# A change to a kernel

A Trainium2 kernel in raw Bass. Each change is traced through the code before it is run; then its result is given, and at the end why.

## The inputs

From the reference program:

~~~python
kernel_name = 'mk_audio_tower_d1_tok_audfeat256_r4_fd8a9b'
~~~

The reference program's inputs, by name, type and shape:

~~~text
x: float32 [4, 750, 64]
L0_tok_W_qry: float32 [64, 64]
L0_tok_W_key: float32 [64, 64]
L0_tok_v: float32 [64]
L0_tok_b: float32 [64]
L0_attn_ln1_g: float32 [64]
L0_attn_ln1_b: float32 [64]
L0_attn_qkv_w: float32 [64, 192]
L0_attn_qkv_b: float32 [192]
L0_attn_bias_table: float32 [1023]
L0_attn_scale: float32 []
L0_attn_proj_w: float32 [64, 64]
L0_attn_proj_b: float32 [64]
L0_attn_ln2_g: float32 [64]
L0_attn_ln2_b: float32 [64]
L0_ffn_gate_w: float32 [64, 8]
L0_ffn_gate_b: float32 [8]
L0_ffn_W1: float32 [8, 64, 128]
L0_ffn_b1: float32 [8, 128]
L0_ffn_W2: float32 [8, 128, 64]
L0_ffn_b2: float32 [8, 64]
~~~

## The kernel

This version passes the check below. Parts that the changes do not touch are left out, as marked.

~~~python
from contextlib import ExitStack
import concourse.bass as bass
from concourse import mybir
ALU = mybir.AluOpType
ACT = mybir.ActivationFunctionType
AX = mybir.AxisListType
F32 = mybir.dt.float32
F32R = mybir.dt.float32r
B, L, C = 4, 750, 64
WIN = 9
NW = L - WIN + 1
P = 14 * WIN
NT = -(-NW // P)
NP = NT * P
HALF = NP // 2
TAIL = WIN - 1
GROUPS = NP // WIN + 1
TW = GROUPS * WIN
QKW = 776
H, E = 128, 8
EPS = 1e-5
BIG = 3.0e38
TABLE = 1023
EDGE = 96
NE = P - EDGE
LO = 32
RC = 3
MH = NW // 2
LEAD = 2 * NW - 2 - (TABLE - 1)
ZW = (NT - 1) * P + NW
GROUPS_T = P // WIN + 1
EXT = ZW + P
def at_least(eng, sem, value):
    if isinstance(value, int) and value <= 0:
        return
    eng.wait_ge(sem, value)
def by_slot(*batches):
    slots = {}
    for b, parts in enumerate(batches):
        for part, slot in enumerate(parts):
            slots.setdefault(slot, []).append((b, part))
    return slots
def audio_tower(nc, xrow, xcol, w_qry, w_key, tok_v, tok_b, ln1_g, ln1_b, qkv_w, qkv_b, rtable, scale,
                proj_w, proj_b, ln2_g, ln2_b, gate_w, gate_b, w1, b1, w2, b2, out):
    with ExitStack() as ctx:
        def sb(name, shape, dt=F32):
            return ctx.enter_context(nc.sbuf_tensor(name, shape, dt))
        def sem(name):
            return ctx.enter_context(nc.semaphore(name))
        ps = ctx.enter_context(nc.psum_tensor("ps", [128, 8, 512], F32))
        table_ext = nc.dram_tensor("table_ext", (EXT,), F32)
        def f32(t):
            return t.bitcast(F32)
# ... lines 54 to 76 left out
        gate_h, gate_l = sb("gate_h", [128, E], F32R), sb("gate_l", [128, E], F32R)
        gateb = sb("gateb", [P, 1, E])
# ... lines 79 to 120 left out
        pick_f = sc[0:LO + E, :, :].rearrange("p a m -> p (a m)")[:, 0:E * H].rearrange("p (e h) -> p e h", e=E)
        nS = hS
        flat = "p a r n -> p (a r n)"
        ts_f, th_f, tl_f = ts.ap().rearrange(flat), th.ap().rearrange(flat), tl.ap().rearrange(flat)
        cwS = tl_f[0:LO + E, 0:B * NP]
        qH = th_f[:, 0:B * NP].rearrange("p (b n) -> p b n", b=B)
        qL = [(tl_f if b < 2 else th_f)[:, (B + b % 2) * NP:(B + b % 2 + 1) * NP] for b in range(B)]
        RG, RH = 5, 6
        ge = ts_f[:, 0:RG * HALF].rearrange("p (k n) -> p k n", k=RG)
# ... lines 130 to 134 left out
        HI_DVE = (2, 5)
        x_in = [sem("x_in0"), sem("x_in1")]
        xrow_in, tokw_in, attw_in, ffnw_in = sem("xrow_in"), sem("tokw_in"), sem("attw_in"), sem("ffnw_in")
        ext_out, hankel_in, stored = sem("ext_out"), sem("hankel_in"), sem("stored")
        pad_set, blank_set, ident_set, const_set, edge_set, mask_step, b2_blank = (
            sem("pad_set"), sem("blank_set"), sem("ident_set"), sem("const_set"), sem("edge_set"),
            sem("mask_step"), sem("b2_blank"))
        prep_dve, prep_mm, prep_act, prep_pool = sem("prep_dve"), sem("prep_mm"), sem("prep_act"), sem("prep_pool")
        qk_mm, k_ev, q_ev = sem("qk_mm"), sem("k_ev"), sem("q_ev")
        sum_dve, sum_pool, tanh_h, tanh_f, tl_dve, tl_pool, f_mm = (
            sem("sum_dve"), sem("sum_pool"), sem("tanh_h"), sem("tanh_f"), sem("tl_dve"), sem("tl_pool"),
            sem("f_mm"))
        smax_chain, shifted, wexp, aw_done = sem("smax_chain"), sem("shifted"), sem("wexp"), sem("aw_done")
        f_copied, fT_mm, h0_off, s2_pow, s3_pow, s2_done, v9_blank = (
            sem("f_copied"), sem("fT_mm"), sem("h0_off"), sem("s2_pow"), sem("s3_pow"), sem("s2_done"),
            sem("v9_blank"))
        n1_even, n1_odd = sem("n1_even"), sem("n1_odd")
        awT_mm, awT_ev, tok_mm, ln1_chain, h0_out, ln1_var, ln1_pow, n1_done = (
            sem("awT_mm"), sem("awT_ev"), sem("tok_mm"), sem("ln1_chain"), sem("h0_out"), sem("ln1_var"),
            sem("ln1_pow"), sem("n1_done"))
        hT_mm, hS_h, hS_l, k_mm, kS_h, kS_l, v_mm, v_h, v_l = (
            sem("hT_mm"), sem("hS_h"), sem("hS_l"), sem("k_mm"), sem("kS_h"), sem("kS_l"), sem("v_mm"),
            sem("v_h"), sem("v_l"))
        q_mm, q_h, q_l, s_mm, s_max, p_done = (sem("q_mm"), sem("q_h"), sem("q_l"), sem("s_mm"),
                                               sem("s_max"), sem("p_done"))
        pT_mm, pT_hi, pT_lo, pv_mm = sem("pT_mm"), sem("pT_hi"), sem("pT_lo"), sem("pv_mm")
        rinv_done, o_read, o_bias, var2, h1_done, var3, n3_done = (
            sem("rinv_done"), sem("o_read"), sem("o_bias"), sem("var2"), sem("h1_done"), sem("var3"),
            sem("n3_done"))
        pool_chain, post_dve, post_mm, nS_h, nS_l, lg_shift, lg_exp, cw_done, cw_h, cw_l, base_done = (
            sem("pool_chain"), sem("post_dve"), sem("post_mm"), sem("nS_h"), sem("nS_l"), sem("lg_shift"),
            sem("lg_exp"), sem("cw_done"), sem("cw_h"), sem("cw_l"), sem("base_done"))
        up_mm, cb_mm, gelu_done, gw_done, gh_act, gh_dve, gl_pool, gl_dve, down_mm = (
            sem("up_mm"), sem("cb_mm"), sem("gelu_done"), sem("gw_done"), sem("gh_act"), sem("gh_dve"),
            sem("gl_pool"), sem("gl_dve"), sem("down_mm"))
        y_copied, yT_mm, y_add, y_sum = sem("y_copied"), sem("yT_mm"), sem("y_add"), sem("y_sum")
        TOKW, ATTW, FFNW = 8 * 16, 12 * 16, 13 * 16
        REST = L - (NT - 1) * P
        KCH = 2 * (WIN // RC)
        KC = 2 * B * E
        block = ctx.enter_context(nc.Block())
        S0 = B * NT
        def x(*slots):
            return tuple(S0 + n for n in slots)
        PE_POST = by_slot((14, 15, 16, 21, 22, 23), x(0, 1, 2, 9, 10, 11), x(14, 15, 17, 25, 26, 28),
                          x(30, 32, 34, 42, 43, 45))
        ACT_POST = by_slot((14, 15, 17, 21, 22), x(1, 2, 4, 10, 11), x(15, 16, 19, 26, 27),
                           x(31, 33, 36, 43, 44, 12, 13, 14, 25, 26, 27))
        DVE_POST = by_slot((7, 7, 7, 8, 8, 11, 11, 12, 12, 12, 15, 16, 17, 17, 17) + (18,) * 4 + (19,) * 4 + (20,) * 4
                           + (21,) * 4 + (22, 23, 23),
                           (13, 13, 13, 14, 14, 17, 17, 17, 18, 18) + x(1, 2, 3, 3, 3, 4, 4, 5, 5, 5, 6, 6, 6, 7, 7, 7,
                                                                       8, 8, 8, 9, 9, 10, 11, 12),
                           (20, 20, 20, 21, 21) + x(0, 0, 1, 1, 1, 15, 16, 18, 18, 18, 19, 20, 20, 20, 21, 21, 21,
                                                            22, 22, 22, 23, 23, 24, 24, 25, 25, 26, 27, 29),
                           x(5, 6, 7, 8, 9, 19, 20, 20, 21, 21, 31, 33, 35, 35, 35, 36, 37, 37, 37, 38, 38, 38,
                             39, 39, 39, 40, 40, 41, 41, 42, 42, 43, 44, 46))
        POOL_POST = by_slot((), (), (0, 0, 0, 0) + x(2, 2, 4, 6), x(1, 10, 10, 16, 23))
        def halves(bank, rows=128):
            return ps[0:rows, bank:bank + 2, 0:HALF]
        def cols(t):
            return t.rearrange("p (h n) -> p h n", h=2)
        def n_dve(k):
            return k // E * len(HI_DVE) + sum(e < k % E for e in HI_DVE)
        @block.sync
        def _(sp):
            def col(t):
                return t.rearrange("(c a) -> c a", a=1)
            sp.wait_ge(pad_set, 1)
            sp.dma_start(xT[:, 0, 0:L], xcol[0]).then_inc(x_in[0], 16)
            sp.wait_ge(blank_set, 1)
            for hf in range(2):
                rows = slice(C * hf, C * hf + C)
# ... lines 207 to 231 left out
            sp.dma_start(table_ext.ap()[LEAD + TABLE:EXT], rtable[0:rest]).then_inc(ext_out, 16)
            for dst, src, n in ((projb, proj_b, C), (g2b, ln2_g, C), (b2b, ln2_b, C), (gateb, gate_b, E)):
                sp.dma_start(dst[:, 0, :], bass.AP(src.tensor, 0, [[0, P], [1, n]])).then_inc(ffnw_in, 16)
            sp.wait_ge(ext_out, 48)
# ... lines 236 to 251 left out
        def add_window(eng, k, r):
            j, res = k // (WIN // RC), RC * (k % (WIN // RC)) + r
            q = qbuf[:, j, res:res + TW].rearrange("p (g i) -> p g i", i=WIN)
            key = kbuf[:, j, res:res + TW].rearrange("p (g i) -> p g i", i=WIN)[:, :, 0:1]
            return eng.tensor_tensor(ts[:, k % 2, r, :].rearrange("p (g i) -> p g i", i=WIN), q,
                                     key.to_broadcast([128, GROUPS, WIN]), ALU.add)
        def low_part(eng, k, r):
            return eng.tensor_tensor(tl[:, k % 2, r, 0:TW], ts[:, k % 2, r, :], f32(th[:, k % 2, r, 0:TW]),
                                     ALU.subtract)
        RP = RC - 1
        @block.gpsimd
        def _(pool):
# ... lines 264 to 268 left out
            nc.gpsimd.memset(pick_f, 0.0).then_inc(mask_step, 1)
            pool.wait_ge(mask_step, 3)
            nc.gpsimd.affine_select(out=ident[:, :], in_=ident[:, :], compare_op=ALU.not_equal, fill=1.0, base=0,
                                    pattern=[[-1, 128]], channel_multiplier=1).then_inc(ident_set, 1)
# ... lines 273 to 275 left out
            nc.gpsimd.affine_select(out=pick_f, in_=pick_f, compare_op=ALU.not_equal, fill=1.0, base=0,
                                    pattern=[[-1, E], [0, H]], channel_multiplier=1).then_inc(mask_step, 1)
            pool.wait_ge(mask_step, 4)
            nc.gpsimd.affine_select(out=bandf, in_=bandf, compare_op=ALU.is_ge, fill=0.0, base=TAIL,
                                    pattern=[[-1, GROUPS_T * WIN]], channel_multiplier=1)
# ... lines 281 to 284 left out
            nc.gpsimd.memset(half_neg[:, :], -0.5).then_inc(const_set, 1)
            pool.wait_ge(mask_step, 5)
            nc.gpsimd.tensor_copy(picker[:, :, :], pick_f).then_inc(prep_pool, 1)
            for k in range(KCH + 1):
                if k < KCH:
                    j = k // (WIN // RC)
                    pool.wait_ge(k_ev, j + 1)
                    pool.wait_ge(q_ev, j + 1)
                    if k >= 2:
                        pool.wait_ge(tl_dve, RP * (k - 1))
                        pool.wait_ge(tl_pool, k - 1)
                    add_window(nc.gpsimd, k, RP).then_inc(sum_pool, 1)
                if k >= 1:
                    pool.wait_ge(tanh_f, k)
                    pool.wait_ge(tanh_h, k)
                    at_least(pool, f_mm, k - 2)
                    low_part(nc.gpsimd, k - 1, RP).then_inc(tl_pool, 1)
            def split(hi, lo, src, after=None):
                nc.gpsimd.tensor_copy(hi, src).then_inc(prep_pool, 1)
                n[0] += 1
                pool.wait_ge(prep_pool, n[0])
                nc.gpsimd.tensor_tensor(lo, src, f32(hi), ALU.subtract)
            n = [1]
            pool.wait_ge(const_set, 1)
            for j in range(2):
                pool.wait_ge(ln1_var, j + 1)
                nc.gpsimd.tensor_tensor(ln[:, 5, :], ln[:, 4, :], half_neg[:, :], ALU.pow).then_inc(ln1_pow, 1)
                pool.wait_ge(ln1_pow, 2 * j + 1)
                nc.gpsimd.tensor_tensor(ln[:, 6, :], ln[:, 0, :], ln[:, 5, :], ALU.mult).then_inc(ln1_pow, 1)
                if j == 0:
                    pool.wait_ge(ffnw_in, FFNW)
                    split(gate_h[:, :], gate_l[:, :], gatew[:, :])
                    split(b2_h[:, :], b2_l[:, :], b2s[:, :])
                    split(w2_hl[:, :, 0, :], w2_hl[:, :, 1, :], w2s[:, :, :])
            for half in (slice(0, E // 2), slice(E // 2, E)):
                split(w1_h[:, half, :], w1_l[:, half, :], w1s[:, half, :])
            nc.gpsimd.memset(f32(cwS[:, :]), 0.0).then_inc(prep_pool, 1)
            pool.wait_ge(n1_even, 2)
            pool.wait_ge(n1_odd, 2)
            for b in range(B):
                nc.gpsimd.tensor_tensor(h0[:, b, :, :], h0[:, b, :, :], b2b[:, :, :].to_broadcast([P, NT, C]),
                                        ALU.add).then_inc(h0_off, 1)
            pool.wait_ge(h0_off, B)
            links = [0]
            def link(ins):
                links[0] += 1
                ins.then_inc(pool_chain, 1)
                pool.wait_ge(pool_chain, links[0])
            def post(b, part):
                def wide(t):
                    return t[:, :, :].to_broadcast([P, NT, C])
                def rows(t):
                    return t.unsqueeze(2).to_broadcast([P, NT, C])
                o = ob[:, b % 2, :, :]
                once, again = n3[b][:, :, 0, :], n3[b][:, :, 1, :]
                if part == 0:
                    pool.wait_ge(o_read, 2 * b + 2)
                    link(nc.gpsimd.tensor_tensor(o, o, ol[:, b % 2, :, :], ALU.add))
                    nc.gpsimd.tensor_tensor(o, o, wide(projb), ALU.add).then_inc(o_bias, 1)
                if part == 1:
                    pool.wait_ge(var2, b + 1)
                    link(nc.gpsimd.tensor_tensor(ln2[:, 5, :], ln2[:, 4, :], half_neg[:, 0:NT], ALU.pow))
                    nc.gpsimd.tensor_tensor(ln2[:, 6, :], ln2[:, 0, :], ln2[:, 5, :], ALU.mult).then_inc(s2_pow, 1)
                if part == 2 and b < B - 1:
                    pool.wait_ge(s2_pow, b + 1)
                    link(nc.gpsimd.tensor_tensor(o, o, rows(ln2[:, 5, :]), ALU.mult))
                    link(nc.gpsimd.tensor_tensor(o, o, rows(ln2[:, 6, :]), ALU.add))
                if part == 3:
                    if b == B - 1:
                        pool.wait_ge(s2_done, 1)
                    link(nc.gpsimd.tensor_tensor(o, o, wide(g2b), ALU.mult))
                    nc.gpsimd.tensor_tensor(h1[:, b, :, :], o, h0[:, b, :, :], ALU.add).then_inc(h1_done, 1)
                if part == 4:
                    pool.wait_ge(var3, b + 1)
                    link(nc.gpsimd.tensor_tensor(ln3[:, 5, :], ln3[:, 4, :], half_neg[:, 0:NT], ALU.pow))
                    nc.gpsimd.tensor_tensor(ln3[:, 6, :], ln3[:, 0, :], ln3[:, 5, :], ALU.mult).then_inc(s3_pow, 1)
                if part == 5:
                    pool.wait_ge(s3_pow, b + 1)
                    at_least(pool, post_mm, 6 * (b - 2) + 2)
                    link(nc.gpsimd.tensor_tensor(once, h1[:, b, :, :], rows(ln3[:, 5, :]), ALU.mult))
                if part == 6:
                    link(nc.gpsimd.tensor_tensor(once, once, rows(ln3[:, 6, :]), ALU.add))
                if part == 7:
                    nc.gpsimd.tensor_copy(again, once).then_inc(n3_done, 1)
            for b, parts in ((0, (0, 1, 2, 3)), (1, (0,)), (0, (4, 5, 6, 7)), (1, (1, 2, 3)), (2, (0,)),
                             (1, (4, 5, 6, 7)), (2, (1, 2, 3))):
                for part in parts:
                    post(b, part)
            for k in range(KC):
                for b, part in POOL_POST.get(S0 + k, ()):
                    post(b, part)
                if k < KC and k % E not in HI_DVE:
                    pool.wait_ge(gh_act, k + 1 - n_dve(k + 1))
                    at_least(pool, down_mm, k - RH + 1)
                    nc.gpsimd.tensor_tensor(gl[:, k % RH, :], gw[:, k % RG, :], f32(gh[:, k % RH, :]),
                                            ALU.subtract).then_inc(gl_pool, 1)
        @block.vector
        def _(dve):
# ... lines 383 to 396 left out
            v_high, v_low = (bass.AP(v9, 2 * n, [[4 * WIN * WIN, 128], [4 * WIN + 4, WIN], [1, 2]]) for n in range(2))
            nc.vector.tensor_copy(v_high, v2[:, :].unsqueeze(1).to_broadcast(nine)).then_inc(prep_dve, 1)
            dve.wait_ge(prep_dve, 1)
            nc.vector.tensor_tensor(v_low, v2[:, :].unsqueeze(1).to_broadcast(nine), f32(v_high),
                                    ALU.subtract).then_inc(prep_dve, 1)
            def queries(j):
                dve.wait_ge(qk_mm, j + 1)
                nc.vector.tensor_scalar(cols(qbuf[:, j, 4:4 + NP]), halves(6), tokb[:, 0:1], None,
                                        ALU.add).then_inc(q_ev, 1)
            def weights():
                dve.wait_ge(attw_in, ATTW)
                w = wqkv[:, 0:2 * C].rearrange("p (n c) -> p n c", n=2).unsqueeze(2).to_broadcast([128, 2, 2, C])
                nc.vector.tensor_scalar(wqk[:, :, :, :], w, gcol[:, 0:1], None, ALU.mult).then_inc(prep_dve, 1)
                dve.wait_ge(prep_dve, 3)
                flat_w = wqk[:, :, :, :].rearrange("p n d c -> p n (d c)")
                nc.vector.tensor_copy(wqk_h[:, :, :], flat_w).then_inc(prep_dve, 1)
                dve.wait_ge(prep_dve, 4)
                nc.vector.tensor_tensor(wqk_l[:, :, :], flat_w, f32(wqk_h[:, :, :]),
                                        ALU.subtract).then_inc(prep_dve, 1)
            def weights_out():
                dve.wait_ge(prep_mm, 3)
                dve.wait_ge(prep_act, 1)
                nc.vector.tensor_tensor(qkc[:, :], ps[:, 6, 0:2], qkb[:, :], ALU.add).then_inc(prep_dve, 1)
                nc.vector.tensor_tensor(tvc[:, :], ps[0:C, 6, 2:3], bvc[:, :], ALU.add).then_inc(prep_dve, 1)
            def values_folded():
                dve.wait_ge(prep_mm, 4)
                dve.wait_ge(ffnw_in, FFNW)
                nc.vector.tensor_scalar(wvp[:, :], ps[:, 6, 128:128 + C], gcol[:, 0:1], scalec[:, 0:1], ALU.mult,
                                        ALU.mult).then_inc(prep_dve, 1)
                dve.wait_ge(prep_dve, 8)
                nc.vector.tensor_copy(wvp_h[:, :], wvp[:, :]).then_inc(prep_dve, 1)
                dve.wait_ge(prep_dve, 9)
                nc.vector.tensor_tensor(wvp_l[:, :], wvp[:, :], f32(wvp_h[:, :]), ALU.subtract).then_inc(prep_dve, 1)
                nc.vector.scalar_tensor_tensor(out=projb[:, 0, :], in0=ps[0:P, 6, 256:256 + C],
                                               scalar=scalec[0:P, 0:1], in1=projb[:, 0, :], op0=ALU.mult,
                                               op1=ALU.add).then_inc(prep_dve, 1)
            def window_softmax(j):
                f = ps[0:P, 4 + j, 0:NT * WIN * 4].rearrange("p (i r l h) -> p i r l h", r=WIN, l=2, h=2)
# ... lines 435 to 445 left out
            def window_weights(j):
# ... lines 447 to 451 left out
                for h in range(2):
# ... lines 453 to 456 left out
                    ins.then_inc(aw_done, 1)
                nc.vector.tensor_reduce(mx[:, j, :], es[:, j, :, :], AX.X, ALU.add).then_inc(smax_chain, 1)
                dve.wait_ge(smax_chain, 4 * j + 3)
                nc.vector.reciprocal(rs[:, j, :], mx[:, j, :]).then_inc(smax_chain, 1)
# ... lines 461 to 509 left out
            def ln1_link(ins):
                lc[0] += 1
                ins.then_inc(ln1_chain, 1)
                dve.wait_ge(ln1_chain, lc[0])
# ... lines 514 to 527 left out
            def row_split(b):
                t = 4 + 2 * (b % 2)
                dve.wait_ge(hS_h, b + 1)
                nc.vector.tensor_tensor(cols(hS[C:128, b, :]), ps[C:128, t:t + 2, 0:HALF], cols(f32(hS[C:128, b, :])),
                                        ALU.subtract).then_inc(hS_l, 1)
            def first_splits(b):
                dve.wait_ge(kS_h, b + 1)
                nc.vector.scalar_tensor_tensor(out=cols(kS[C:128, b, :]), in0=ps[C:128, 2:4, 0:HALF],
                                               scalar=qkc[C:128, 1:2], in1=cols(f32(kS[C:128, b, :])),
                                               op0=ALU.add, op1=ALU.subtract).then_inc(kS_l, 1)
                dve.wait_ge(q_h, b + 1)
                nc.vector.scalar_tensor_tensor(out=cols(qL[b]), in0=halves(0), scalar=qkc[:, 0:1],
# ... lines 540 to 544 left out
            def normalize(b):
                j = b // 2
                dve.wait_ge(ln1_pow, 2 * j + 2)
                at_least(dve, hT_mm, b - 1)
                for i in range(NT):
                    ins = nc.vector.tensor_scalar(n1[:, 0, i, :, :], h0[:, b, i, :].unsqueeze(1).to_broadcast([P, 2, C]),
                                                  ln[:, 5, i:i + 1], ln[:, 6, i:i + 1], ALU.mult, ALU.add)
                ins.then_inc(n1_even, 1)
# ... lines 553 to 567 left out
            def scores(n):
                i = n % NT
                dve.wait_ge(s_mm, n + 1)
                at_least(dve, p_done, n - 1)
                bias = bass.AP(hankel, P * i + NW - 1, [[ZW, P], [-MH, 2], [-1, MH]])
                s = bass.AP(ps, 2 * (i % 2) * 512, [[8 * 512, P], [513, 2], [1, MH]])
                nc.vector.tensor_tensor_reduce(
                    out=sc[:, i % 2, :].rearrange("p (h m) -> p h m", h=2), in0=s, in1=bias, scale=-1.0, scalar=BIG,
                    op0=ALU.add, op1=ALU.min, accum_out=nmax[:, i % 2:i % 2 + 1]).then_inc(s_max, 1)
            def probs_low(n):
                i = n
                at_least(dve, pv_mm, n - 1)
                for h in range(2):
                    dve.wait_ge(pT_hi, 2 * n + h + 1)
                    c = slice(HALF * h, HALF * h + HALF)
                    nc.vector.tensor_tensor(pT_l[:, i % 2, c], ps[0:P, 4 + h, 0:HALF], f32(pT_h[:, i % 2, c]),
                                            ALU.subtract).then_inc(pT_lo, 1)
            def attention_out(n):
# ... lines 586 to 592 left out
                o = ps[0:P, 6, 0:3 * 2 * C].rearrange("p (i l c) -> p i l c", l=2, c=C)
                r = rinv[:, tiles].unsqueeze(2).to_broadcast([P, 3, C])
                nc.vector.tensor_tensor(ob[:, b % 2, tiles, :], o[:, :, 0, :], r, ALU.mult)
                nc.vector.tensor_tensor(ol[:, b % 2, tiles, :], o[:, :, 1, :], r, ALU.mult).then_inc(o_read, 1)
            links = [0]
            def post(b, part):
                def link(ins):
                    links[0] += 1
                    return ins.then_inc(post_dve, 1)
                def wide(t):
                    return t.unsqueeze(2).to_broadcast([P, NT, E])
                lg, eq, p, s1, s2 = (pt[:, n, :, :] for n in range(5))
                top, total, inv, first = (pm[:, n, :] for n in range(4))
                rk = rank[:, :].unsqueeze(1).to_broadcast([P, NT, E])
                def pick(step, src, sel):
                    if step == 0:
                        link(nc.vector.tensor_reduce(top, src, AX.X, ALU.max))
                    if step == 1:
                        link(nc.vector.tensor_tensor(eq, src, wide(top), ALU.is_equal))
                    if step == 2:
                        link(nc.vector.tensor_tensor(eq, eq, rk, ALU.mult))
                    if step == 3:
                        link(nc.vector.tensor_reduce(first, eq, AX.X, ALU.max))
                    if step == 4:
                        link(nc.vector.tensor_tensor(sel, eq, wide(first), ALU.is_equal))
                at_least(dve, post_dve, links[0])
                if part < 5:
                    if part == 0:
                        dve.wait_ge(o_bias, b + 1)
                    ins = row_moments(part, link, ob[:, b % 2, :, :], st2, ln2, 1.0 / C, EPS)
                    if part == 4:
                        ins.then_inc(var2, 1)
                elif part < 10:
                    if part == 5:
                        dve.wait_ge(h1_done, b + 1)
                    ins = row_moments(part - 5, link, h1[:, b, :, :], st3, ln3, 1.0 / C, EPS)
                    if part == 9:
                        ins.then_inc(var3, 1)
                elif part < 12:
                    h = part - 10
                    dve.wait_ge(nS_h, 2 * b + h + 1)
                    c = slice(HALF * h, HALF * h + HALF)
                    nc.vector.tensor_tensor(nS[C:128, b, c], ps[C:128, 7, 0:HALF], f32(nS[C:128, b, c]),
                                            ALU.subtract).then_inc(nS_l, 1)
                elif part == 12:
                    dve.wait_ge(post_mm, 6 * b + 3)
                    link(nc.vector.tensor_tensor(lg, ps[0:P, 7, 0:NT * E].rearrange("p (i e) -> p i e", e=E),
                                                 gateb[:, :, :].to_broadcast([P, NT, E]), ALU.add))
                elif part == 13:
                    link(nc.vector.tensor_reduce(top, lg, AX.X, ALU.max))
                elif part == 14:
                    nc.vector.tensor_tensor(lg, lg, wide(top), ALU.subtract).then_inc(lg_shift, 1)
                elif part == 15:
                    dve.wait_ge(lg_exp, b + 1)
                    link(nc.vector.tensor_reduce(total, lg, AX.X, ALU.add))
                elif part == 16:
                    link(nc.vector.reciprocal(inv, total))
                elif part == 17:
                    link(nc.vector.tensor_tensor(p, lg, wide(inv), ALU.mult))
                elif part < 23:
                    pick(part - 18, p, s1)
                elif part == 23:
                    link(nc.vector.scalar_tensor_tensor(out=lg, in0=s1, scalar=-2.0, in1=p, op0=ALU.mult, op1=ALU.add))
                elif part < 29:
                    pick(part - 24, lg, s2)
                elif part == 29:
                    link(nc.vector.tensor_tensor(s1, s1, s2, ALU.add))
                elif part == 30:
                    nc.vector.tensor_tensor(cws[:, :, :], s1, p, ALU.mult).then_inc(cw_done, 1)
                elif part < 33:
                    h = part - 31
                    dve.wait_ge(cw_h, 2 * b + h + 1)
                    c = slice(NP * b + HALF * h, NP * b + HALF * h + HALF)
                    nc.vector.tensor_tensor(cwS[LO:LO + E, c], ps[0:E, 7, 0:HALF], f32(cwS[0:E, c]),
                                            ALU.subtract).then_inc(cw_l, 1)
                else:
                    dve.wait_ge(post_mm, 6 * b + 6)
                    nc.vector.tensor_tensor(h1[:, b, :, :], ps[0:P, 7, 0:NT * C].rearrange("p (i c) -> p i c", c=C),
                                            h1[:, b, :, :], ALU.add).then_inc(base_done, 1)
            scores(0)
            scores(1)
            for n in range(B * NT):
                if n >= 3 and n % 3 == 0:
                    attention_out(n // 3 - 1)
                probs_low(n)
                if n + 2 < B * NT:
                    scores(n + 2)
                for b, part in DVE_POST.get(n, ()):
                    post(b, part)
            attention_out(2 * B - 1)
            def y_down(n):
                b, hf = n // 2, n % 2
                tiles = slice(3 * hf, 3 * hf + 3)
                dve.wait_ge(yT_mm, n + 1)
                y = ps[0:P, 6, 0:3 * 128].rearrange("p (t l c) -> p t l c", l=2, c=C)
                nc.vector.tensor_tensor(yo[:, b, tiles, :], y[:, :, 0, :], h1[:, b, tiles, :], ALU.add).then_inc(y_add, 1)
                dve.wait_ge(y_add, n + 1)
                nc.vector.tensor_tensor(yo[:, b, tiles, :], y[:, :, 1, :], yo[:, b, tiles, :], ALU.add).then_inc(y_sum, 1)
            for k in range(KC + 1):
                for b, part in DVE_POST.get(S0 + k, ()):
                    post(b, part)
                if k < KC:
                    dve.wait_ge(gelu_done, k + 1)
                    dve.wait_ge(cb_mm, k + 1)
                    at_least(dve, gl_pool, k - RG + 1 - n_dve(k - RG + 1) if k >= RG else 0)
                    nc.vector.tensor_tensor(gw[:, k % RG, :], ge[:, k % RG, :], ps[:, 2 + k % 2, 0:HALF],
                                            ALU.mult).then_inc(gw_done, 1)
# ... lines 700 to 711 left out
        def y_up(act, n):
            act.wait_ge(down_mm, E * (n + 1))
            at_least(act, yT_mm, n - 1)
            nc.scalar.activation(ysb[:, n % 2, :], ps[:, 4 + n % 2, 0:HALF], ACT.Copy).then_inc(y_copied, 1)
        @block.scalar
        def _(act):
            def keys(j):
                act.wait_ge(qk_mm, j + 1)
                if j == 0:
                    act.wait_ge(edge_set, 1)
                nc.scalar.activation(cols(kbuf[:, j, 0:NP]), halves(4), ACT.Copy).then_inc(k_ev, 1)
            def tanhs(k):
                act.wait_ge(sum_dve, RP * (k + 1))
                act.wait_ge(sum_pool, k + 1)
                at_least(act, f_mm, k - 1)
                nc.scalar.activation(th[:, k % 2, :, 0:TW], ts[:, k % 2, :, :], ACT.Tanh).then_inc(tanh_h, 1)
                nc.scalar.activation(ts[:, k % 2, :, :], ts[:, k % 2, :, :], ACT.Tanh).then_inc(tanh_f, 1)
            def window_exp(j):
                act.wait_ge(shifted, j + 1)
                nc.scalar.activation(es[:, j, :, :], es[:, j, :, :], ACT.Exp).then_inc(wexp, 1)
            def scores_out(j):
                act.wait_ge(f_mm, (j + 1) * (WIN // RC))
                at_least(act, fT_mm, j)
                nc.scalar.activation(cols(frow[:, :]), halves(2 * j, 4 * WIN), ACT.Copy).then_inc(f_copied, 1)
# ... lines 736 to 747 left out
            def weights_up(b):
                act.wait_ge(awT_mm, b + 1)
                at_least(act, tok_mm, b - 1)
                t, n = 6 - 4 * (b % 2), b % 2
                nc.scalar.activation(awT[:, n, :, :].rearrange("p (h i) n -> p h (i n)", h=2), halves(t, P), ACT.Copy)
                nc.scalar.activation(awE[:, n, 0:4, EDGE:P], ps[0:TAIL, t, HALF:HALF + 4 * NE]
                                     .rearrange("p (i n) -> p i n", n=NE), ACT.Copy)
                nc.scalar.activation(awE[:, n, 4, EDGE:P], ps[0:TAIL, t + 1, HALF:HALF + NE],
                                     ACT.Copy).then_inc(awT_ev, 1)
            def normalize(b):
                j, hf = b // 2, b % 2
                act.wait_ge(ln1_pow, 2 * j + 2)
                at_least(act, hT_mm, b - 1)
                for i in range(NT):
                    n = NT * hf + i
                    ins = nc.scalar.activation(n1[:, hf, i, :, :], h0[:, b, i, :].unsqueeze(1).to_broadcast([P, 2, C]),
                                               ACT.Identity, bias=ln[:, 6, n:n + 1], scale=ln[:, 5, n:n + 1])
                ins.then_inc(n1_odd, 1)
            def row_high(b):
                act.wait_ge(hT_mm, b + 1)
                nc.scalar.activation(cols(hS[:, b, :]), halves(4 + 2 * (b % 2)), ACT.Copy).then_inc(hS_h, 1)
            def high_parts(b):
                act.wait_ge(k_mm, b + 1)
                nc.scalar.activation(cols(kS[:, b, :]), halves(2), ACT.Identity, bias=qkc[:, 1:2]).then_inc(kS_h, 1)
                act.wait_ge(q_mm, b + 1)
                nc.scalar.activation(cols(qH[:, b, :]), halves(0), ACT.Identity, bias=qkc[:, 0:1]).then_inc(q_h, 1)
                act.wait_ge(v_mm, b + 1)
                nc.scalar.activation(v_hl[:, b, :, 0, :], ps[0:P, 4 + 2 * (b % 2), 0:NT * C]
                                     .rearrange("p (i c) -> p i c", c=C), ACT.Copy).then_inc(v_h, 1)
# ... lines 777 to 793 left out
            def probs(n):
                b, i = n // NT, n % NT
                act.wait_ge(s_max, n + 1)
                at_least(act, pT_mm, 2 * (n - 1))
                if i % 3 == 0:
                    at_least(act, rinv_done, 2 * (b - 1) + i // 3 + 1)
                nc.scalar.activation(pr[:, i % 2, 0:NW], sc[:, i % 2, :], ACT.Exp, bias=nmax[:, i % 2:i % 2 + 1],
                                     scale=-1.0, accum_out=rsum[:, i:i + 1]).then_inc(p_done, 1)
            def probs_high(n):
                i = n
                at_least(act, pv_mm, n - 1)
                for h in range(2):
                    act.wait_ge(pT_mm, 2 * n + h + 1)
                    nc.scalar.activation(pT_h[:, i % 2, HALF * h:HALF * h + HALF], ps[0:P, 4 + h, 0:HALF],
                                         ACT.Copy).then_inc(pT_hi, 1)
            def post(b, part):
                if 5 <= part < 8:
                    act.wait_ge(s2_pow, b + 1)
                    for i in range(2 * (part - 5), 2 * (part - 5) + 2):
                        o = ob[:, b % 2, i, :]
                        ins = nc.scalar.activation(o, o, ACT.Identity, bias=ln2[:, 6, i:i + 1], scale=ln2[:, 5, i:i + 1])
                    if part == 7:
                        ins.then_inc(s2_done, 1)
                if part >= 8:
                    act.wait_ge(s3_pow, b + 1)
                    at_least(act, post_mm, 6 * (b - 2) + 2)
                    for i in range(2 * (part - 8), 2 * (part - 8) + 2):
                        ins = nc.scalar.activation(n3[b][:, i, :, :], h1[:, b, i, :].unsqueeze(1).to_broadcast([P, 2, C]),
                                                   ACT.Identity, bias=ln3[:, 6, i:i + 1], scale=ln3[:, 5, i:i + 1])
                    if part == 10:
                        ins.then_inc(n3_done, 1)
                if part < 2:
                    h = part
                    act.wait_ge(post_mm, 6 * b + h + 1)
                    nc.scalar.activation(nS[:, b, HALF * h:HALF * h + HALF], ps[:, 7, 0:HALF],
                                         ACT.Copy).then_inc(nS_h, 1)
                if part == 2:
                    act.wait_ge(lg_shift, b + 1)
                    nc.scalar.activation(pt[:, 0, :, :], pt[:, 0, :, :], ACT.Exp).then_inc(lg_exp, 1)
                if part in (3, 4):
                    h = part - 3
                    act.wait_ge(post_mm, 6 * b + h + 4)
                    if b == 0 and h == 0:
                        act.wait_ge(prep_pool, 7)
                    nc.scalar.activation(cwS[0:E, NP * b + HALF * h:NP * b + HALF * h + HALF], ps[0:E, 7, 0:HALF],
                                         ACT.Copy).then_inc(cw_h, 1)
            probs(0)
            for n in range(B * NT):
                probs_high(n)
                if n + 1 < B * NT:
                    probs(n + 1)
                for b, part in ACT_POST.get(n, ()):
                    post(b, part)
            HI_LAG = 2
            for k in range(KC + HI_LAG):
                for b, part in ACT_POST.get(S0 + k, ()):
                    post(b, part)
                if k < KC:
# ... lines 852 to 864 left out
        def _(pe):
            mm, tp = nc.tensor.matmul, nc.tensor.transpose
            def split_mm(o, pairs, start=True, stop=True):
                for n, (a, b) in enumerate(pairs):
                    ins = mm(o, a, b, start=start and n == 0, stop=stop and n == len(pairs) - 1)
                return ins
            def keys_queries(j):
                pe.wait_ge(x_in[j], 16)
                if j == 1:
                    pe.wait_ge(k_ev, 1)
                    pe.wait_ge(q_ev, 1)
                for w, bank in ((wk2, 4), (wq2, 6)):
                    for h in range(2):
                        ins = mm(ps[:, bank + h, 0:HALF], w[:, :], xT[:, j, HALF * h:HALF * h + HALF],
                                 start=True, stop=True)
                ins.then_inc(qk_mm, 1)
            def weights():
                pe.wait_ge(attw_in, ATTW)
                pe.wait_ge(ident_set, 1)
                pe.wait_ge(q_ev, 2)
                w = wqkv[0:C, 0:2 * C].rearrange("p (n c) -> p n c", n=2)
                for n in range(2):
                    for half in (slice(0, C), slice(C, 128)):
                        ins = mm(ps[half, 6, n:n + 1], w[:, n, :], bcol[0:C, :], start=True, stop=True)
                    ins.then_inc(prep_mm, 1)
                mm(ps[0:C, 6, 2:3], wqkv[0:C, 2 * C:3 * C], bcol[0:C, :], start=True, stop=True)
                tp(ps[0:C, 6, 64:64 + C], wqkv[0:C, 2 * C:3 * C], ident[0:C, 0:C]).then_inc(prep_mm, 1)
            def value_weights():
                pe.wait_ge(prep_act, 1)
                pe.wait_ge(prep_dve, 7)
                for half in (slice(0, C), slice(C, 128)):
                    ins = mm(ps[half, 6, 128:128 + C], wvt[:, :], wproj[:, :], start=True, stop=True)
                mm(ps[0:P, 6, 256:256 + C], tvc[:, 0:1].to_broadcast([C, P]), wproj[:, :],
                   start=True, stop=True).then_inc(prep_mm, 1)
# ... lines 899 to 916 left out
            def window_rows(j):
                pe.wait_ge(f_copied, j + 1)
                for i in range(NT):
                    m = 4 * WIN * i
                    ins = tp(ps[0:P, 4 + j, m:m + 4 * WIN], frow[:, P * i:P * i + P], ident[0:4 * WIN, 0:4 * WIN])
                ins.then_inc(fT_mm, 1)
# ... lines 923 to 954 left out
            def rows_up(b):
                pe.wait_ge(n1_odd if b % 2 else n1_even, b // 2 + 1)
                at_least(pe, v_l, b - 1)
                if b == 0:
                    pe.wait_ge(shifted, 2)
                if b == 1:
                    pe.wait_ge(awT_ev, 3)
                for i in range(NT):
                    ins = tp(ps[:, 4 + 2 * (b % 2) + i // 3, P * (i % 3):P * (i % 3) + P],
                             n1[:, b % 2, i, :, :].rearrange("p d c -> p (d c)"), ident[0:P, 0:P])
                ins.then_inc(hT_mm, 1)
            def project(b):
# ... lines 967 to 980 left out
                for i in range(NT):
                    x = hS[:, b, P * i:P * i + P]
                    ins = split_mm(ps[0:P, 4 + 2 * (b % 2), C * i:C * i + C], [(x, wvp_h[:, :]), (x, wvp_l[:, :])])
                ins.then_inc(v_mm, 1)
            pe.wait_ge(tokw_in, TOKW)
# ... lines 986 to 1011 left out
            def scores(n):
                b, i = n // NT, n % NT
                at_least(pe, s_max, n - 1)
                for h in range(2):
                    keys = kS[:, b, (MH - 1) * h:(MH - 1) * h + MH + 1]
                    ins = split_mm(ps[0:P, 2 * (i % 2) + h, 0:MH + 1],
                                   [(qH[:, b, P * i:P * i + P], keys), (qL[b][:, P * i:P * i + P], keys)])
                ins.then_inc(s_mm, 1)
            def probs_up(n):
                i = n
                pe.wait_ge(p_done, n + 1)
                if n == 0:
                    pe.wait_ge(edge_set, 2)
                at_least(pe, pT_lo, 2 * n)
                for m in range(NT):
                    ins = tp(ps[0:P, 4 + m // 3, P * (m % 3):P * (m % 3) + P], pr[:, i % 2, P * m:P * m + P],
                             ident[0:P, 0:P])
                    if m % 3 == 2:
                        ins.then_inc(pT_mm, 1)
            def values(n):
                b, i = n // NT, n % NT
                if i % 3 == 0:
                    at_least(pe, o_read, n // 3)
                o = ps[0:P, 6, 2 * C * (i % 3):2 * C * (i % 3) + 2 * C]
                for part, (pT, ready) in enumerate(((pT_h, pT_hi), (pT_l, pT_lo))):
                    for m in range(NT):
                        if m % 3 == 0:
                            pe.wait_ge(ready, 2 * n + m // 3 + 1)
                        ins = mm(o, pT[:, i % 2, P * m:P * m + P], v_hl[:, b, m, :, :].rearrange("p l c -> p (l c)"),
                                 start=(part == 0 and m == 0), stop=(part == 1 and m == NT - 1))
                ins.then_inc(pv_mm, 1)
            def post(b, step):
                if step < 2:
                    if step == 0:
                        pe.wait_ge(n3_done, b + 1)
                        at_least(pe, base_done, b)
                    else:
                        pe.wait_ge(nS_l, 2 * b + 1)
                    for i in range(3):
                        ins = tp(ps[:, 7, P * i:P * i + P],
                                 n3[b][:, 3 * step + i, :, :].rearrange("p d c -> p (d c)"), ident[0:P, 0:P])
                elif step == 2:
                    pe.wait_ge(nS_l, 2 * b + 2)
                    if b == 0:
                        pe.wait_ge(prep_pool, 7)
                    for i in range(NT):
                        x = nS[:, b, P * i:P * i + P]
                        ins = split_mm(ps[0:P, 7, E * i:E * i + E], [(x, gate_h[:, :]), (x, gate_l[:, :])])
                elif step < 5:
                    if step == 3:
                        pe.wait_ge(cw_done, b + 1)
                    else:
                        pe.wait_ge(cw_l, 2 * b + 1)
                    for i in range(3):
                        ins = tp(ps[0:E, 7, P * i:P * i + P], cws[:, 3 * (step - 3) + i, :], ident[0:P, 0:P])
                else:
                    pe.wait_ge(cw_l, 2 * b + 2)
                    for i in range(NT):
                        c = cwS[:, NP * b + P * i:NP * b + P * i + P]
                        ins = split_mm(ps[0:P, 7, C * i:C * i + C], [(c, b2_h[:, :]), (c, b2_l[:, :])])
                ins.then_inc(post_mm, 1)
            scores(0)
            scores(1)
            for n in range(B * NT):
                probs_up(n)
                if n + 2 < B * NT:
                    scores(n + 2)
                values(n)
                for b, step in PE_POST.get(n, ()):
                    post(b, step)
            def up(k):
                n, e = k // E, k % E
                b, hf = n // 2, n % 2
                x = nS[:, b, HALF * hf:HALF * hf + HALF]
                at_least(pe, gelu_done, k - 1)
                split_mm(ps[:, k % 2, 0:HALF], [(w1_h[:, e, :], x), (w1_l[:, e, :], x)]).then_inc(up_mm, 1)
                at_least(pe, gw_done, k - 1)
                mm(ps[:, 2 + k % 2, 0:HALF], picker[:, e, :], cwS[:, HALF * n:HALF * n + HALF],
                   start=True, stop=True).then_inc(cb_mm, 1)
            def down(k):
                n, e = k // E, k % E
                if e in HI_DVE:
                    pe.wait_ge(gl_dve, n_dve(k + 1))
                else:
                    pe.wait_ge(gl_pool, k + 1 - n_dve(k + 1))
                if e == 0:
                    at_least(pe, y_copied, n - 1)
                w = w2_hl[:, e, :, :].rearrange("p l c -> p (l c)")
                split_mm(ps[:, 4 + n % 2, 0:HALF], [(w, gh[:, k % RH, :]), (w, gl[:, k % RH, :])],
                         start=(e == 0), stop=(e == E - 1)).then_inc(down_mm, 1)
            def y_rows(n):
                pe.wait_ge(y_copied, n + 1)
                at_least(pe, y_sum, n)
                for t in range(3):
                    ins = tp(ps[0:P, 6, 128 * t:128 * t + 128], ysb[:, n % 2, P * t:P * t + P], ident[:, :])
                ins.then_inc(yT_mm, 1)
            pe.wait_ge(s_max, B * NT)
            LAG = 5
            for k in range(KC + LAG):
                if k % (2 * E) == 0 and k < KC:
                    pe.wait_ge(base_done, k // (2 * E) + 1)
                if k == E:
                    pe.wait_ge(o_read, 2 * B)
                if k < KC:
                    up(k)
                for b, step in PE_POST.get(S0 + k, ()):
                    post(b, step)
                if k >= LAG:
                    down(k - LAG)
# ... lines 1121 to 1123 left out
_INS = ['x', 'x_columns', 'L0_tok_W_qry', 'L0_tok_W_key', 'L0_tok_v', 'L0_tok_b', 'L0_attn_ln1_g', 'L0_attn_ln1_b',
# ... lines 1125 to 1127 left out
def kernel(**inputs):
# ... lines 1129 to 1133 left out
    for name in _INS:
# ... lines 1135 to 1145 left out
        args.append(nc.dram_tensor(f"in_{name}", a.shape, mybir.dt.from_np(a.dtype), kind="ExternalInput").ap())
    args.append(nc.dram_tensor("out_0", (B, NW, C), F32, kind="ExternalOutput").ap())
# ... lines 1148 to 1151 left out
~~~

## The check

Each version is built for the chip and then run in the instruction-level simulator with its race detector on. The run must end, and the outputs must be finite and agree with the reference within bounds. A version can fail by a data race, a semaphore race, a deadlock, NaN or inf, wrong values, a read of memory that it has not written, or a refusal by the build. The simulator fills memory that was never written with NaN and refuses most reads of bytes that still belong to an earlier tile. The race detector takes semaphore waits and drains, with what follows from them, as order. Queue order serves between TensorE's matmuls and transposes, except in the row-tile case below; on another engine it does not order a compute instruction's write after an earlier compute instruction's read, whatever the distance. It also counts as data races, when nothing orders them, two engines on one PSUM bank and 32-partition quadrant, reads included; two matmuls from different row tiles of one tiling mode into one bank and quadrant; and two Pool instructions in which different Q7 cores both read or both write the same 16 partitions, the cores being counted from each operand's start partition. A wait on an engine's compute instruction covers its earlier compute instructions. Most reads of SBUF or PSUM bytes last written under another tensor's name are refused, padding included.

## Change 1, to the kernel above

~~~diff
--- before.py
+++ after.py
@@ -148,6 +148,7 @@
         f_copied, fT_mm, h0_off, s2_pow, s3_pow, s2_done, v9_blank = (
             sem("f_copied"), sem("fT_mm"), sem("h0_off"), sem("s2_pow"), sem("s3_pow"), sem("s2_done"),
             sem("v9_blank"))
+        n3T_mm, lg_mm, lg_read, cwT_mm, b2_mm = sem("n3T_mm"), sem("lg_mm"), sem("lg_read"), sem("cwT_mm"), sem("b2_mm")
         n1_even, n1_odd = sem("n1_even"), sem("n1_odd")
         awT_mm, awT_ev, tok_mm, ln1_chain, h0_out, ln1_var, ln1_pow, n1_done = (
             sem("awT_mm"), sem("awT_ev"), sem("tok_mm"), sem("ln1_chain"), sem("h0_out"), sem("ln1_var"),
@@ -176,19 +177,19 @@
         S0 = B * NT
         def x(*slots):
             return tuple(S0 + n for n in slots)
-        PE_POST = by_slot((14, 15, 16, 21, 22, 23), x(0, 1, 2, 9, 10, 11), x(14, 15, 17, 25, 26, 28),
-                          x(30, 32, 34, 42, 43, 45))
-        ACT_POST = by_slot((14, 15, 17, 21, 22), x(1, 2, 4, 10, 11), x(15, 16, 19, 26, 27),
-                           x(31, 33, 36, 43, 44, 12, 13, 14, 25, 26, 27))
+        PE_POST = by_slot((14, 15, 16, 21, 22, 23), (20,) + x(0, 2, 11, 13, 15), x(6, 9, 16, 26, 28, 30),
+                          x(23, 25, 32, 42, 44, 46))
+        ACT_POST = by_slot((14, 15, 17, 21, 22), (20,) + x(1, 5, 12, 14), x(7, 10, 19, 27, 29),
+                           x(24, 26, 35, 43, 45, 13, 14, 15, 20, 21, 22))
         DVE_POST = by_slot((7, 7, 7, 8, 8, 11, 11, 12, 12, 12, 15, 16, 17, 17, 17) + (18,) * 4 + (19,) * 4 + (20,) * 4
                            + (21,) * 4 + (22, 23, 23),
-                           (13, 13, 13, 14, 14, 17, 17, 17, 18, 18) + x(1, 2, 3, 3, 3, 4, 4, 5, 5, 5, 6, 6, 6, 7, 7, 7,
-                                                                       8, 8, 8, 9, 9, 10, 11, 12),
-                           (20, 20, 20, 21, 21) + x(0, 0, 1, 1, 1, 15, 16, 18, 18, 18, 19, 20, 20, 20, 21, 21, 21,
-                                                            22, 22, 22, 23, 23, 24, 24, 25, 25, 26, 27, 29),
-                           x(5, 6, 7, 8, 9, 19, 20, 20, 21, 21, 31, 33, 35, 35, 35, 36, 37, 37, 37, 38, 38, 38,
-                             39, 39, 39, 40, 40, 41, 41, 42, 42, 43, 44, 46))
-        POOL_POST = by_slot((), (), (0, 0, 0, 0) + x(2, 2, 4, 6), x(1, 10, 10, 16, 23))
+                           (13, 13, 13, 14, 14, 17, 17, 17, 18, 18, 21) + x(1, 3, 3, 4, 5, 5, 6, 6, 6, 7, 7, 7, 8, 8, 8,
+                                                                           9, 9, 9, 10, 10, 12, 14, 16),
+                           (20, 20, 20, 21, 21) + x(0, 0, 0, 0, 1, 7, 10, 17, 17, 18, 19, 19, 20, 20, 20, 21, 21, 21,
+                                                    22, 22, 22, 23, 23, 23, 24, 24, 27, 29, 31),
+                           x(10, 11, 11, 12, 12, 17, 18, 18, 19, 19, 24, 26, 33, 33, 34, 35, 35, 36, 36, 36, 37, 37, 37,
+                             38, 38, 38, 39, 39, 39, 40, 40, 43, 45, 47))
+        POOL_POST = by_slot((), (), (0, 0, 0, 0) + x(1, 2, 3, 4), x(6, 13, 13, 16, 20))
         def halves(bank, rows=128):
             return ps[0:rows, bank:bank + 2, 0:HALF]
         def cols(t):
@@ -360,7 +361,7 @@
                     nc.gpsimd.tensor_tensor(ln3[:, 6, :], ln3[:, 0, :], ln3[:, 5, :], ALU.mult).then_inc(s3_pow, 1)
                 if part == 5:
                     pool.wait_ge(s3_pow, b + 1)
-                    at_least(pool, post_mm, 6 * (b - 2) + 2)
+                    at_least(pool, n3T_mm, 2 * (b - 1))
                     link(nc.gpsimd.tensor_tensor(once, h1[:, b, :, :], rows(ln3[:, 5, :]), ALU.mult))
                 if part == 6:
                     link(nc.gpsimd.tensor_tensor(once, once, rows(ln3[:, 6, :]), ALU.add))
@@ -635,10 +636,11 @@
                     nc.vector.tensor_tensor(nS[C:128, b, c], ps[C:128, 7, 0:HALF], f32(nS[C:128, b, c]),
                                             ALU.subtract).then_inc(nS_l, 1)
                 elif part == 12:
-                    dve.wait_ge(post_mm, 6 * b + 3)
-                    link(nc.vector.tensor_tensor(lg, ps[0:P, 7, 0:NT * E].rearrange("p (i e) -> p i e", e=E),
-                                                 gateb[:, :, :].to_broadcast([P, NT, E]), ALU.add))
+                    dve.wait_ge(lg_mm, b + 1)
+                    nc.vector.tensor_tensor(lg, ps[0:P, 7, 0:NT * E].rearrange("p (i e) -> p i e", e=E),
+                                            gateb[:, :, :].to_broadcast([P, NT, E]), ALU.add).then_inc(lg_read, 1)
                 elif part == 13:
+                    dve.wait_ge(lg_read, b + 1)
                     link(nc.vector.tensor_reduce(top, lg, AX.X, ALU.max))
                 elif part == 14:
                     nc.vector.tensor_tensor(lg, lg, wide(top), ALU.subtract).then_inc(lg_shift, 1)
@@ -666,7 +668,7 @@
                     nc.vector.tensor_tensor(cwS[LO:LO + E, c], ps[0:E, 7, 0:HALF], f32(cwS[0:E, c]),
                                             ALU.subtract).then_inc(cw_l, 1)
                 else:
-                    dve.wait_ge(post_mm, 6 * b + 6)
+                    dve.wait_ge(b2_mm, b + 1)
                     nc.vector.tensor_tensor(h1[:, b, :, :], ps[0:P, 7, 0:NT * C].rearrange("p (i c) -> p i c", c=C),
                                             h1[:, b, :, :], ALU.add).then_inc(base_done, 1)
             scores(0)
@@ -816,7 +818,7 @@
                         ins.then_inc(s2_done, 1)
                 if part >= 8:
                     act.wait_ge(s3_pow, b + 1)
-                    at_least(act, post_mm, 6 * (b - 2) + 2)
+                    at_least(act, n3T_mm, 2 * (b - 1))
                     for i in range(2 * (part - 8), 2 * (part - 8) + 2):
                         ins = nc.scalar.activation(n3[b][:, i, :, :], h1[:, b, i, :].unsqueeze(1).to_broadcast([P, 2, C]),
                                                    ACT.Identity, bias=ln3[:, 6, i:i + 1], scale=ln3[:, 5, i:i + 1])
@@ -824,7 +826,7 @@
                         ins.then_inc(n3_done, 1)
                 if part < 2:
                     h = part
-                    act.wait_ge(post_mm, 6 * b + h + 1)
+                    act.wait_ge(n3T_mm, 2 * b + h + 1)
                     nc.scalar.activation(nS[:, b, HALF * h:HALF * h + HALF], ps[:, 7, 0:HALF],
                                          ACT.Copy).then_inc(nS_h, 1)
                 if part == 2:
@@ -832,7 +834,7 @@
                     nc.scalar.activation(pt[:, 0, :, :], pt[:, 0, :, :], ACT.Exp).then_inc(lg_exp, 1)
                 if part in (3, 4):
                     h = part - 3
-                    act.wait_ge(post_mm, 6 * b + h + 4)
+                    act.wait_ge(cwT_mm, 2 * b + h + 1)
                     if b == 0 and h == 0:
                         act.wait_ge(prep_pool, 7)
                     nc.scalar.activation(cwS[0:E, NP * b + HALF * h:NP * b + HALF * h + HALF], ps[0:E, 7, 0:HALF],
@@ -1040,36 +1042,38 @@
                         ins = mm(o, pT[:, i % 2, P * m:P * m + P], v_hl[:, b, m, :, :].rearrange("p l c -> p (l c)"),
                                  start=(part == 0 and m == 0), stop=(part == 1 and m == NT - 1))
                 ins.then_inc(pv_mm, 1)
+            last_post = []
             def post(b, step):
+                if last_post:
+                    c, s = last_post[-1]
+                    pe.wait_ge(*((nS_l, 2 * c + s + 1), (nS_l, 2 * c + s + 1), (lg_read, c + 1), (cw_l, 2 * c + s - 2),
+                                 (cw_l, 2 * c + s - 2), (base_done, c + 1))[s])
+                last_post.append((b, step))
                 if step < 2:
-                    if step == 0:
-                        pe.wait_ge(n3_done, b + 1)
-                        at_least(pe, base_done, b)
-                    else:
-                        pe.wait_ge(nS_l, 2 * b + 1)
+                    pe.wait_ge(n3_done, b + 1)
                     for i in range(3):
                         ins = tp(ps[:, 7, P * i:P * i + P],
                                  n3[b][:, 3 * step + i, :, :].rearrange("p d c -> p (d c)"), ident[0:P, 0:P])
+                    ins.then_inc(n3T_mm, 1)
                 elif step == 2:
                     pe.wait_ge(nS_l, 2 * b + 2)
                     if b == 0:
                         pe.wait_ge(prep_pool, 7)
                     for i in range(NT):
-                        x = nS[:, b, P * i:P * i + P]
-                        ins = split_mm(ps[0:P, 7, E * i:E * i + E], [(x, gate_h[:, :]), (x, gate_l[:, :])])
+                        y = nS[:, b, P * i:P * i + P]
+                        ins = split_mm(ps[0:P, 7, E * i:E * i + E], [(y, gate_h[:, :]), (y, gate_l[:, :])])
+                    ins.then_inc(lg_mm, 1)
                 elif step < 5:
-                    if step == 3:
-                        pe.wait_ge(cw_done, b + 1)
-                    else:
-                        pe.wait_ge(cw_l, 2 * b + 1)
+                    pe.wait_ge(cw_done, b + 1)
                     for i in range(3):
                         ins = tp(ps[0:E, 7, P * i:P * i + P], cws[:, 3 * (step - 3) + i, :], ident[0:P, 0:P])
+                    ins.then_inc(cwT_mm, 1)
                 else:
                     pe.wait_ge(cw_l, 2 * b + 2)
                     for i in range(NT):
                         c = cwS[:, NP * b + P * i:NP * b + P * i + P]
                         ins = split_mm(ps[0:P, 7, C * i:C * i + C], [(c, b2_h[:, :]), (c, b2_l[:, :])])
-                ins.then_inc(post_mm, 1)
+                    ins.then_inc(b2_mm, 1)
             scores(0)
             scores(1)
             for n in range(B * NT):
~~~

### Trace

1. Hunks in order.
 - New semaphores n3T_mm, lg_mm, lg_read, cwT_mm, b2_mm.
 - PE_POST, ACT_POST, DVE_POST and POOL_POST get new slots. Batch 1's first transpose moves into the attention loop (slot 20), and batches now interleave on PSUM bank 7.
 - Pool part 5 and ACT parts 8 to 10 guard n3 with `n3T_mm, 2 * (b - 1)`.
 - DVE part 12 waits lg_mm and increments lg_read instead of linking post_dve. Part 13 waits lg_read. The last part waits b2_mm.
 - ACT parts 0/1 wait n3T_mm and parts 3/4 wait cwT_mm.
 - PE post waits for the reader of the previous post through last_post and increments one semaphore per kind.

2. Constants: NW = 742, P = 126, NT = 6, S0 = 24, E = 8, KC = 64. PE order on bank 7, as batch.step@slot: 0.0@14, 0.1@15, 0.2@16, 1.0@20, 0.3@21, 0.4@22, 0.5@23, 1.1@x0, 1.2@x2, 2.0@x6, 2.1@x9, 1.3@x11, 1.4@x13, 1.5@x15, 2.2@x16, 3.0@x23, 3.1@x25, 2.3@x26, 2.4@x28, 2.5@x30, 3.2@x32, 3.3@x42, 3.4@x44, 3.5@x46.

3. Does any new semaphore count out of batch order? n3T_mm runs 0,0,1,1,2,2,3,3. The others run 0 to 3. nS_h on ACT is at 14, 15, 20, x1, x7, x10, x24, x26, and nS_l on DVE is at 15, 16, 21, x1, x7, x10, x24, x26. Both are in order. cw_h and cw_l keep batch order too. Each has one producing engine, so `2 * b + h + 1` names the right increment.

4. Is bank 7 overwritten while still being read? Before 0.3@21 the last post is (1, 0), so PE waits nS_l ≥ 3. That is DVE part 10, which itself waited nS_h ≥ 3, so ACT's read is covered as well. Before 1.1@x0 the wait is base_done ≥ 1. Before 2.0@x6 it is lg_read ≥ 2. Before 1.3@x11 it is nS_l ≥ 6. The Trainium skill's PSUM page asks for a guard by bank and quadrant, and the `pe.wait_ge(*(...)[s])` line gives one.

5. Does the attention loop still move? At slot 21 PE waits nS_l ≥ 3 and cw_done ≥ 1. DVE slot 21 runs batch 0 parts 27 to 30, then batch 1 part 10. It needs ACT part 0 at slot 20, which needs n3T_mm ≥ 3 from PE slot 20. scores(23) was issued on PE before the post. At slot 22 cw_l ≥ 1 comes from DVE part 31@22, and at 23 cw_l ≥ 2 from part 32@23. n3_done ≥ 2 at slot 20 needs the Pool prelude: o_read ≥ 6 (DVE n = 18) and var3 ≥ 2 (DVE 18). This part moves.

6. Are lg and cws overwritten early? Part 12 of batch 1 (x3) comes after the wait on all links through part 29 of batch 0. Part 13 waits lg_read, which replaces the lost link. Part 30 of batch 1 (x10) writes cws after DVE's cw_h ≥ 2, which follows cwT_mm ≥ 2, so PE's transposes have read it. Both close.

7. n3 guards: for b = 2 the wait is 2, meaning both transposes of batch 0. For b = 3 it is 4, meaning both of batch 1. These are the same events as the old post_mm values 2 and 8. Closed.

8. Batch 1 in the expert loop: PE 1.2@x2, DVE 12@x3, 14@x4, ACT 2@x5, DVE 15@x5. ACT's slot-5 posts precede its body 5, and its body 4 likely needs nothing from DVE beyond gw(4). 2.0@x6 needs n3_done ≥ 3 from Pool x4. Pool's body 3 needs the high part of k = 3, which a lag of 2 places in ACT iteration 5. PE has issued up(5) by then, so this moves.

9. Batch 3's layer norm crosses Pool and ACT. Pool slots are x(6, 13, 13, 16, 20): part 0@x6, part 1@x13, part 2@x13 (no-op for b = 3), part 3@x16, part 4@x20. ACT's tail puts parts 5, 6, 7 at x13, x14, x15 and parts 8, 9, 10 at x20, x21, x22. Can ACT's part 5 at x13 meet its wait?
 - It runs `act.wait_ge(s2_pow, b + 1)`, so s2_pow ≥ 4. The fourth increment is Pool part 1 of batch 3, at the head of Pool iteration 13.
 - Pool reaches that only after its body k = 12. There 12 % 8 = 4 is not in HI_DVE = (2, 5), so it runs `pool.wait_ge(gh_act, k + 1 - n_dve(k + 1))`. n_dve(13) = 1·2 + 1 = 3, so gh_act ≥ 10.
 - The experts k = 0..12 outside HI_DVE are 0, 1, 3, 4, 6, 7, 8, 9, 11, 12, which is ten. The wait therefore needs the high part of k = 12 itself.

10. When does ACT issue the high part of k = 12? The loop is `HI_LAG = 2` with `for k in range(KC + HI_LAG)`. The body is partly left out (lines 852 to 864). The two extra trips and the name show that the high part of k − 2 is made in iteration k. So gh for 12 comes in iteration 14, after ACT's posts at x13.
 - ACT at x13 waits for Pool's iteration 13. Pool's body 12 waits for ACT's iteration 14. ACT executes its stream in order, so neither moves.

11. Does the count disagree with the passing code? There, part 1 was at Pool x10, needing body 9 (9 % 8 = 1, a Pool expert), whose high part comes in ACT iteration 11. ACT part 5 was at x12, so that was satisfied. For part 4, Pool x23 needed body 22 (22 % 8 = 6), whose high part comes in ACT iteration 24, and ACT part 8 was at x25. Both old pairs left a gap of two slots, which fits a lag of 2. The new pairs have gap 0.

12. The second pair repeats the fault. ACT part 8 at x20 waits s3_pow ≥ 4 from Pool x20, after body 19. 19 % 8 = 3 is a Pool expert, and its high part comes in ACT iteration 21. This would be a second cycle.

13. Could Pool pass the first cycle another way? s2_pow is incremented only in Pool part 1, and Pool's queue is in order. DVE cannot supply gh_act, since its own counter is gh_dve. DVE var2 ≥ 4 at x12 arrives but does not help. No other exit appears in the printed lines.

14. Remaining places: PE at k = 16 needs base_done ≥ 2 from DVE x16, where y_down's placement is partly left out. The cycle of steps 9 and 10 is met first in any case.

15. Weighing: bank 7, the counts and the buffers close. The schedule makes ACT at expert slot 13 wait on Pool, which waits on ACT's slot 14. This holds on every schedule, with only the lagged high part inferred from HI_LAG. The forecast is a hang, with ACT stuck on s2_pow ≥ 4 and Pool on gh_act ≥ 10.

Verdict before the run: it deadlocks (chance of passing: 7 in 100).

### Result

The version deadlocked.

~~~text
DeadlockException: Deadlock detected!
simulate(): machine quiescent with 13 timeline(s) still parked — deadlock:
  Core 0: ACT waits for PL, PL waits for ACT.
  Core 0: ACT is stuck at I-2062 (Activation, kernel.py:816): s2_pow (Sem137) is 3 and must be >= 4. PL I-342 (TensorTensor, kernel.py:348) would add 1, but comes 5 instructions after I-334, where PL is stuck.
  Core 0: PL is stuck at I-334 (EventSemaphore, just before kernel.py:380): gh_act (Sem197) is 8 and must be >= 9. ACT I-2069 (Activation, kernel.py:862) would add 1, but comes 5 instructions after I-2062, where ACT is stuck; 39 more instructions would add to it.
  Core 0: SP is stuck at I-105 (DMACopy, kernel.py:249): y_sum (Sem205) is 0 and must be >= 2. DVE I-1294 (TensorTensor, kernel.py:692) would add 1, but comes 29 instructions after I-1248, where DVE is stuck; 7 more instructions would add to it.
  Core 0: PE is stuck at I-3662 (Matmult, kernel.py:871): gelu_done (Sem195) is 13 and must be >= 14. ACT I-2066 (Activation, kernel.py:856) would add 1, but comes 3 instru
~~~

## Trying a fix

Steps 9, 10 and 12 found it: ACT at 3 of s2_pow ≥ 4, Pool at 8 of gh_act ≥ 9, so body 11, one earlier than forecast. Batch 3's ACT slots must trail Pool's by two; both triples move, part 10 staying before part 0 at x24.

~~~diff
--- before.py
+++ after.py
@@ -181,5 +181,5 @@
                           x(23, 25, 32, 42, 44, 46))
         ACT_POST = by_slot((14, 15, 17, 21, 22), (20,) + x(1, 5, 12, 14), x(7, 10, 19, 27, 29),
-                           x(24, 26, 35, 43, 45, 13, 14, 15, 20, 21, 22))
+                           x(24, 26, 35, 43, 45, 15, 16, 17, 22, 23, 23))
         DVE_POST = by_slot((7, 7, 7, 8, 8, 11, 11, 12, 12, 12, 15, 16, 17, 17, 17) + (18,) * 4 + (19,) * 4 + (20,) * 4
                            + (21,) * 4 + (22, 23, 23),
~~~

Pool x13 needs the high part of 12 from ACT iteration 14, and x20 that of 19 from iteration 21; ACT now waits at x15 and x22. Pool x16 follows ACT iteration 17, hence part 7. Part 10 at x23 precedes part 0 at x24, and PE's 3.0 follows up(23). The new risk is a y_up or y_rows placement in the left-out lines, or a fault the hang hid; both look smaller than the evidence for the cure. Chance of passing: 85 in 100.

The patched version passed the check.

The run confirms the cure: ACT's two batch 3 triples now trail Pool's x13 and x20. The patched version was not run on a chip, and the second triple was not tested alone. The iterations given for the high parts are inferred from `HI_LAG`, because the ACT body is left out. The change's Pool, PE and DVE slots stay. Given up are the earlier ACT slots, with parts 9 and 10 now sharing x23.

## Why change 1 failed

A Pool post at slot p needs ACT iterations up to p + 1 when expert p - 1 is outside `HI_DVE`, so an ACT post that it feeds belongs at p + 2 or later. The old slots kept exactly that distance. A chip would hang too: the Trainium skill's TensorE page makes ACT strict FIFO, and its hang page names unsatisfiable waits.

The trace in hindsight. The forecast was right. Steps 9 and 10 decided it, with the lag inferred from `HI_LAG`; the message fits that lag.

Step 15 is false in "Pool on gh_act ≥ 10": Pool stops one body earlier, at k = 11. Its "which waits on ACT's slot 14" is likewise false: the missing increment is in iteration 13. The k = 12 wait of step 9 is in the code but was never reached, so step 14's "is met first in any case" is false too.

Step 8's "beyond gw(4)" rested on left-out lines and names a need that is not there: ACT's body 4 has no wait of its own on DVE.

Step 12's second cycle, Pool x20 against ACT x20, was not run alone: the patched version moves both ACT triples at once.

To carry over. When hand-placed work is moved between slots of in-order engine loops, check each cross-engine pair against the loops' own waits: here an ACT post fed by Pool slot p must come after ACT iteration p + 1 whenever Pool body p - 1 takes its high part from ACT.
